# A change to a kernel

A Trainium2 kernel in raw Bass. Each change is traced through the code before it is run; then its result is given, and at the end why.

## The inputs

From the reference program:

~~~python
kernel_name = 'mk_conv_seq_d1_conv_nchw256_fca91c'
_drawn_inputs = setup_inputs
def setup_inputs(seed: int = 0):
    np.random.seed(seed)
    _w = jnp.asarray
    def _rec_inputs():
        import jax
        import jax.numpy as jnp
        _gk = jax.random.key(seed)
        x = -0.0002091 + 1 * jax.random.normal(jax.random.fold_in(_gk, 1), (32, 256, 56, 56), jnp.float32)
        return x
    x = _rec_inputs()
    def _L0_conv_setup():
        import jax, jax.numpy as jnp
        import numpy as np
        N, C, H, W = (32, 256, 56, 56)
        COUT = 256
        E = 4
        D = 64
        EPS = 1e-05
        def _batchnorm(x, scale, bias):
            m = jnp.mean(x, axis=(0, 2, 3), keepdims=True)
            v = jnp.var(x, axis=(0, 2, 3), keepdims=True)
            xn = (x - m) * jax.lax.rsqrt(v + EPS)
            return xn * scale[None, :, None, None] + bias[None, :, None, None]
        key = jax.random.key(seed)
        ks = jax.random.split(key, 8)
        x = jax.random.normal(ks[0], (N, C, H, W), dtype=jnp.float32)
        dw_w = jax.random.normal(ks[1], (C, 1, 3, 3), dtype=jnp.float32) * 0.1
        bn1_scale = jnp.ones((C,), jnp.float32)
        bn1_bias = jnp.zeros((C,), jnp.float32)
        proj_w = jax.random.normal(ks[2], (D, C), dtype=jnp.float32) * 0.05
        proj_b = jnp.zeros((D,), jnp.float32)
        prototypes = jax.random.normal(ks[3], (E, D), dtype=jnp.float32) * 0.02
        gamma = jnp.array(1.0, jnp.float32)
        expert_w = jax.random.normal(ks[4], (E, COUT, C), dtype=jnp.float32) * 0.05
        bn2_scale = jnp.ones((COUT,), jnp.float32)
        bn2_bias = jnp.zeros((COUT,), jnp.float32)
        return {'x': x, 'dw_w': dw_w, 'bn1_scale': bn1_scale, 'bn1_bias': bn1_bias, 'proj_w': proj_w, 'proj_b': proj_b, 'prototypes': prototypes, 'gamma': gamma, 'expert_w': expert_w, 'bn2_scale': bn2_scale, 'bn2_bias': bn2_bias}
    _L0_conv_all = _L0_conv_setup()
    _L0_conv_in = {k: v for k, v in _L0_conv_all.items() if k in ('dw_w', 'bn1_scale', 'bn1_bias', 'proj_w', 'proj_b', 'prototypes', 'gamma', 'expert_w', 'bn2_scale', 'bn2_bias', )}
    del _L0_conv_all
    return {
        "x": x,
        "L0_conv_dw_w": _L0_conv_in["dw_w"],
        "L0_conv_bn1_scale": _L0_conv_in["bn1_scale"],
        "L0_conv_bn1_bias": _L0_conv_in["bn1_bias"],
        "L0_conv_proj_w": _L0_conv_in["proj_w"],
        "L0_conv_proj_b": _L0_conv_in["proj_b"],
        "L0_conv_prototypes": _L0_conv_in["prototypes"],
        "L0_conv_gamma": _L0_conv_in["gamma"],
        "L0_conv_expert_w": _L0_conv_in["expert_w"],
        "L0_conv_bn2_scale": _L0_conv_in["bn2_scale"],
        "L0_conv_bn2_bias": _L0_conv_in["bn2_bias"],
    }
def setup_inputs(seed=0):
    import zlib
    import numpy as np
    out = dict(_drawn_inputs(seed))
    spreads = {'L0_conv_bn1_scale': (1.0, 0.2),
     'L0_conv_bn1_bias': (0.0, 0.1),
     'L0_conv_proj_b': (0.0, 0.676),
     'L0_conv_bn2_scale': (1.0, 0.2),
     'L0_conv_bn2_bias': (0.0, 0.1)}
    factors = {}
    for name, (base, spread) in spreads.items():
        noise = np.random.default_rng([zlib.crc32(name.encode()), seed]).standard_normal(out[name].shape)
        drawn = base * np.exp(spread * noise) if base else spread * noise
        out[name] = jnp.asarray(drawn.astype(out[name].dtype))
    for name, factor in factors.items():
        out[name] = (out[name] * factor).astype(out[name].dtype)
    return out
~~~

## The kernel

This version passes the check below. Parts that the changes do not touch are left out, as marked.

~~~python
from contextlib import ExitStack
import concourse.bass as bass
from concourse import mybir
fp32 = mybir.dt.float32
f32r = mybir.dt.float32r
ALU = mybir.AluOpType
ACT = mybir.ActivationFunctionType
AX = mybir.AxisListType
N, C, H, W = 32, 256, 56, 56
E, D, COUT = 4, 64, 256
EPS = 1e-5
P = 128
# ... lines 13 to 27 stand in the diff
SLOTS = 4
BANK = 512
BLOCKS = COUT // 32
def tap(dy, dx):
    return 3 * (dy + 1) + dx + 1
def span(d, n):
    return max(0, -d), min(n, n - d)
def wait(engine, sem, value):
    if isinstance(value, int) and value <= 0:
        return
    engine.wait_ge(sem, value)
def exists(unit):
    return not isinstance(unit, int) or unit >= 0
def build(nc, x, dw, bn1s, bn1b, projT, projb, proto, protoT, gamma, expT, bn2s, bn2b, out):
    conv = nc.dram_tensor("conv_scratch", (G, P, PIX), fp32, kind="Internal").ap()
# ... lines 43 to 53 stand in the diff
            return ctx.enter_context(nc.sbuf_tensor(name, shape, dt))
        def sem(name):
# ... lines 56 to 61 stand in the diff
        y32 = sb("y_full", [P, 2, G, CH])
        yh = sb("y_high", [P, SLOTS, G, CH], f32r)
        yl = sb("y_low", [P, SLOTS, G, CH], f32r)
        wload = yb[:, 0, 0:G * E * COUT].rearrange("p (k n) -> p k n", k=G)
        pload = yb[:, 1, 0:G * D].rearrange("p (k n) -> p k n", k=G)
# ... lines 67 to 74 left out
        logit_t = sb("logit_pixels", [P, TILES, 32])
        top = sb("top_logit", [P, TILES])
        centered = sb("centered", [P, 2, TILES, E])
        ex = sb("exps", [P, 2, TILES, E])
        total = sb("exp_sum", [P, TILES])
        inv_total = sb("exp_sum_inverse", [P, TILES])
# ... lines 81 to 92 stand in the diff
        block_mv = sb("block_mean_var", [P, BLOCKS, 2])
        block_st = sb("block_stats_out", [P, BLOCKS, 3])
        channel_st = sb("channel_stats", [P, G, 4, 3])
        bnp = sb("bn_params", [P, 4, G])
        mv = sb("mean_var", [P, G, 2])
# ... lines 98 to 104 left out
        pn2 = sb("prototype_norms", [P, 2])
        banks = [ctx.enter_context(nc.psum_tensor(f"bank{i}", [P, BANK], fp32)) for i in range(8)]
        expert_ps = [(banks[0], banks[1]), (banks[2], banks[3])]
        q_ps = banks[4]
# ... lines 109 to 118 stand in the diff
        cross_ready, q_ready = sem("q_cross_ready"), sem("q_ready")
        turned, top_ready = sem("logits_turned"), sem("top_ready")
# ... lines 121 to 127 stand in the diff
        q_done, qq_ready = sem("q_done"), sem("qq_ready")
        dist_done, logits_ready = sem("dist_done"), sem("logits_ready")
        centered_ready, exp_ready, gates_ready = sem("centered_ready"), sem("exp_ready"), sem("gates_ready")
        experts_done, mix_begun, mixed = sem("experts_done"), sem("mix_begun"), sem("mixed")
        transposed, mix_measured = sem("transposed"), sem("mix_measured")
        mix_out = [sem(f"mix_stored{i}") for i in range(SLOTS)]
        x_again = [sem(f"x_reloaded{i}") for i in range(RING)]
        mix_in = [sem(f"mix_reloaded{i}") for i in range(RING)]
# ... lines 136 to 153 stand in the diff
                sp.dma_start(qb[D:P, :], projb.rearrange("(p a) -> p a", a=1)).then_inc(params, 16)
                sp.dma_start(pload, projT.rearrange("(k p) d -> p k d", k=G)).then_inc(params, 16)
                sp.dma_start(wload, expT.rearrange("(k p) n -> p k n", k=G)).then_inc(params, 16)
                sp.wait_ge(cleared, 1)
# ... lines 158 to 183 stand in the diff
                    if not (last and j + SLOTS - 1 >= SLOTS):
                        wait(sp, y_high, c)
                        load_chunk(c + SLOTS - 1, (j + SLOTS - 1) % SLOTS)
                    sp.wait_ge(transposed, TILES * (c + 1))
                    for a in range(4):
                        sp.dma_start(mix_blocks[c, a], mo[32 * a:32 * a + 32, j // 2, :, j % 2]).then_inc(mix_out[j], 16)
            staged(sp, ITS2, body2)
# ... lines 191 to 206 stand in the diff
            for k in range(RING - 1):
                load_pair(k // G, k % G, k)
            def body3(it, last):
                for k in range(RING):
                    u = RING * it + k
                    ahead = k + RING - 1
                    slot = ahead % RING
                    sp.wait_ge(out_ready, u + 1)
                    sp.dma_start(out_units[u], yb[:, k, :]).then_inc(out_stored[k], 16)
# ... lines 216 to 227 stand in the diff
            def body2(it, last):
                for j in range(SLOTS):
                    c = SLOTS * it + j
                    pool.wait_ge(y_high, c + 1)
                    nc.gpsimd.tensor_tensor(yl[:, j], y32[:, j % 2], yh[:, j].bitcast(fp32),
                                            ALU.subtract).then_inc(y_low, 1)
            staged(pool, ITS2, body2)
        @block.scalar
# ... lines 236 to 278 stand in the diff
                if piece == 0:
                    act.wait_ge(conv_in[j % SLOTS], 16 * (it + 1 + j // SLOTS))
                    wait(act, y_low, c - 1)
                    wait(act, experts_done, 2 * TILES * (c - SLOTS + 1))
                g = piece // 2
                y = (y32[:, j % 2], yh[:, j % SLOTS])[piece % 2]
                done = nc.scalar.activation(y[:, g].rearrange("p (t a i) -> p a t i", t=TILES, i=32),
                                            cv[:, j % SLOTS, g].rearrange("p (a t i) -> p a t i", t=TILES, i=32),
                                            ACT.Relu,
                                            scale=aff[:, 0, 0, g:g + 1], bias=aff[:, 0, 1, g:g + 1])
                if piece == 3:
                    done.then_inc(y_high, 1)
            def cross(c, j):
                act.wait_ge(q_done, c + 1)
                wait(act, q_ready, c)
                nc.scalar.activation(q_cross[:, :], q_ps[D:P, :], ACT.Identity, bias=qb[D:P, :]).then_inc(cross_ready, 1)
            def square(c, j):
                act.wait_ge(q_ready, c + 1)
                nc.scalar.activation(qq[D:P, j % 2], qq[0:D, j % 2], ACT.Square).then_inc(qq_ready, 1)
            def logits(c, j):
                act.wait_ge(dist_done, c + 1)
                wait(act, centered_ready, c - 1)
                nc.scalar.activation(logit_rows[:, j % 2], q_ps[:, 0:P], ACT.Identity,
                                     scale=gam[:, 2:3], bias=pn2[:, 1:2]).then_inc(logits_ready, 1)
            def exps(c, j):
                act.wait_ge(centered_ready, c + 1)
                wait(act, gates_ready, c - 1)
                nc.scalar.activation(ex[:, j % 2], centered[:, j % 2], ACT.Exp).then_inc(exp_ready, 1)
            def begin_mix(c, j, t):
                if t == 0:
                    act.wait_ge(gates_ready, c + 1)
                act.wait_ge(experts_done, 2 * (TILES * c + t) + 1)
                wait(act, transposed, TILES * (c - 1) + t + 1)
                nc.scalar.activation(mix[:, t], expert_ps[t % 2][0][:, 0:COUT], ACT.Copy,
                                     scale=gate[:, j % 2, t, 0:1]).then_inc(mix_begun, 1)
# ... lines 314 to 320 left out
            def body2(it, last):
                for j in range(SLOTS):
                    c = SLOTS * it + j
                    more, two_more = not (last and j + 1 >= SLOTS), not (last and j + 2 >= SLOTS)
                    begin_mix(c, j, 0)
                    if more:
# ... lines 327 to 347 stand in the diff
                for k in range(RING):
# ... lines 349 to 374 stand in the diff
                wait(pe, logits_ready, c)
                passes = [(w, y, k) for k in range(G) for w, y in ((proj_for_high, yh), (proj_for_low, yl))]
                for i, (w, y, k) in enumerate(passes):
                    done = nc.tensor.matmul(q_ps[:, :], w[:, k, :], y[:, j % SLOTS, k, :],
                                            start=i == 0, stop=i == len(passes) - 1)
                done.then_inc(q_done, 1)
            def distances(c, j):
                pe.wait_ge(qq_ready, c + 1)
                pixels = qq[:, j % 2, :].rearrange("p (t a i) -> p a t i", t=TILES, i=32)
                for a in range(4):
                    done = nc.tensor.matmul(q_ps[32 * a:32 * a + 32, 0:P], to_dist[:, :], pixels[:, a],
                                            start=True, stop=True)
                done.then_inc(dist_done, 1)
            def experts(c, j, t):
                for half in range(2):
                    if half == 0:
                        wait(pe, expert_added, (E - 2) * (TILES * c + t - 2) + 1)
                    else:
                        wait(pe, mixed, TILES * c + t - 1)
                    passes = [(y, w, k) for k in range(G) for y, w in ((yh, wh), (yh, wl), (yl, wh))]
                    for i, (y, w, k) in enumerate(passes):
                        done = nc.tensor.matmul(expert_ps[t % 2][half][:, :], y[:, j, k, t * P:(t + 1) * P],
                                                w[:, k, half * BANK:(half + 1) * BANK],
                                                start=i == 0, stop=i == len(passes) - 1)
                    done.then_inc(experts_done, 1)
# ... lines 400 to 402 left out
            def body2(it, last):
                for j in range(SLOTS):
                    c = SLOTS * it + j
                    more = not (last and j + 1 >= SLOTS)
# ... lines 407 to 416 left out
        def _(dve):
            steps = [0]
            def then(instruction):
                instruction.then_inc(setup, 1)
                steps[0] += 1
                dve.wait_ge(setup, steps[0])
            nc.vector.memset(pro[:, :], 0.0)
            then(nc.vector.memset(to_dist[:, :], 0.0))
            nc.vector.memset(to_dist[D:P, 0:E], 1.0).then_inc(cleared, 1)
            dve.wait_ge(params, 16 * N_PARAM_DMAS)
            dve.wait_ge(ident_ready, 1)
            for whole, high, low in ((wload, wh[:, :, :], wl[:, :, :]),
                                     (pload[:, :, 0:D], proj_for_high[:, :, 0:D], proj_for_high[:, :, D:2 * D])):
                then(nc.vector.tensor_copy(high, whole))
# ... lines 431 to 474 stand in the diff
                norm_steps[0] += 1
                dve.wait_ge(norm_step, norm_steps[0])
            def normalise(n):
                nc.vector.tensor_scalar(var_eps[:, :], mv[:, :, 1], EPS, None, ALU.add).then_inc(var_ready, 1)
                dve.wait_ge(root_ready, n + 1)
                step(nc.vector.reciprocal(inverse[:, :], root_of[:, :]))
                step(nc.vector.tensor_tensor(newton[:, :], inverse[:, :], inverse[:, :], ALU.mult))
                step(nc.vector.tensor_tensor(newton[:, :], newton[:, :], var_eps[:, :], ALU.mult))
                step(nc.vector.tensor_scalar(newton[:, :], newton[:, :], -0.5, 1.5, ALU.mult, ALU.add))
                step(nc.vector.tensor_tensor(inverse[:, :], inverse[:, :], newton[:, :], ALU.mult))
                step(nc.vector.tensor_tensor(aff[:, n, 0], inverse[:, :], bnp[:, 2 * n], ALU.mult))
# ... lines 486 to 494 stand in the diff
                wait(dve, dist_done, c - 1)
                nc.vector.tensor_tensor(qq[0:D, j % 2], q_ps[0:D, :], q_cross[:, :], ALU.add).then_inc(q_ready, 1)
            def turn(c, j):
                dve.wait_ge(logits_ready, c + 1)
                wait(dve, centered_ready, c)
# ... lines 500 to 510 left out
            def sum_exps(c, j):
                dve.wait_ge(exp_ready, c + 1)
                wait(dve, gates_ready, c)
                nc.vector.tensor_reduce(out=total[:, :], in_=ex[:, j % 2], axis=AX.X,
                                        op=ALU.add).then_inc(total_ready, 1)
# ... lines 516 to 518 left out
            def gates(c, j):
                dve.wait_ge(inverse_ready, c + 1)
                wait(dve, mixed, TILES * (c - 1))
                nc.vector.tensor_tensor(gate[:, j % 2], ex[:, j % 2],
                                        inv_total[:, :].unsqueeze(2).broadcast_to([P, TILES, E]),
                                        ALU.mult).then_inc(gates_ready, 1)
            def add_expert(c, j, t, e):
                if e == 1:
                    dve.wait_ge(mix_begun, TILES * c + t + 1)
                else:
                    dve.wait_ge(expert_added, (E - 2) * (TILES * c + t) + e - 1)
# ... lines 530 to 543 left out
            def measure(c, it, j, t):
# ... lines 545 to 549 left out
                done = nc.vector.bn_stats(st2[:, pair, b, :], mo[:, pair, b].rearrange("p r q -> p (r q)"))
                if t == TILES - 1:
                    done.then_inc(mix_measured, 1)
            def aggregate(it):
                dve.wait_ge(mix_measured, SLOTS * (it + 1))
                nc.vector.tensor_scalar(st2_all[:, it, :, 0], st2[:, 0, :, 0], float(SLOTS), None, ALU.mult)
                for b in range(BLOCKS):
                    done = nc.vector.bn_aggr(body_mv[:, b, :], st2[:, :, b, :])
                done.then_inc(body_aggregated, 1)
                dve.wait_ge(body_aggregated, it + 1)
                nc.vector.tensor_copy(st2_all[:, it, :, 1], body_mv[:, :, 0])
                nc.vector.tensor_scalar(st2_all[:, it, :, 2], body_mv[:, :, 1], float(SLOTS * P), None,
                                        ALU.mult).then_inc(stats2_kept, 1)
# ... lines 563 to 565 left out
            def body2(it, last):
                for j in range(SLOTS):
                    c = SLOTS * it + j
                    more = not (last and j + 1 >= SLOTS)
# ... lines 570 to 586 left out
            staged(dve, ITS2, body2)
            transpose(CHUNKS - 1, ITS2 - 1, SLOTS - 1, TILES - 1)
            for j in range(2):
                for t in range(TILES):
# ... lines 591 to 603 stand in the diff
            def body3(it, last):
                for k in range(RING):
                    dve.wait_ge(x_again[k], 16 * (it + 1))
                    dve.wait_ge(mix_in[k], 16 * (it + 1))
# ... lines 608 to 614 stand in the diff
    from concourse.bass_utils import run_bass_kernel_spmd
    arr = {k.replace("L0_conv_", ""): np.asarray(v) for k, v in inputs.items()}
    laid = {
        "x": arr["x"],
        "dw": arr["dw_w"].reshape(C, 9),
# ... lines 620 to 633 left out
~~~

## The check

Each version is built for the chip and then run in the instruction-level simulator with its race detector on. The run must end, and the outputs must be finite and agree with the reference within bounds. A version can fail by a data race, a semaphore race, a deadlock, NaN or inf, wrong values, a read of memory that it has not written, or a refusal by the build. The simulator fills memory that was never written with NaN and refuses most reads of bytes that still belong to an earlier tile.

## Change 1, to the kernel above

~~~diff
--- before.py
+++ after.py
@@ -13,15 +13,20 @@
 G = C // P
 HW = H * W
 PIX = N * HW
-UNITS = N * G
-RING = 4
+IMAGES = 2
+BLOCKS0 = P // 32
+QUARTER = HW // 4
+Q_ROWS = H // 4
+SUB_ROWS = Q_ROWS // 2
 ROWS = 8
 PARTS = H // ROWS
 TAPS = [(dy, dx) for dy in (-1, 0, 1) for dx in (-1, 0, 1)]
-PE_TAPS = [[(0, 0), (-1, 0), (1, 0)], [(0, 0), (-1, 0), (1, 0), (0, -1)]]
+PE_TAPS = [[(0, 0)], [(0, 0), (-1, 0)]]
 DVE_TAPS = [[t for t in TAPS if t not in on_pe] for on_pe in PE_TAPS]
 MAX_PE_TAPS = max(map(len, PE_TAPS))
 HALF = HW // 2
+UNITS = N * G
+RING = 4
 TILES = 4
 CH = TILES * P
 CHUNKS = PIX // CH
@@ -43,11 +48,13 @@
     mixd = nc.dram_tensor("mixed_scratch", (G, P, PIX), fp32, kind="Internal").ap()
     x_units = x.rearrange("n (g p) h w -> (n g) p (h w)", g=G)
     out_units = out.rearrange("n (g p) h w -> (n g) p (h w)", g=G)
-    conv_units = conv.rearrange("g p (n q) -> n g p q", n=N)
+    conv_images = conv.rearrange("g p (n q) -> g n p q", n=N)
+    conv_quarters = conv.rearrange("g (b c) (n a q) -> g n b a c q", c=32, n=N, a=4)
     mix_units = mixd.rearrange("g p (n q) -> n g p q", n=N)
     conv_chunks = conv.rearrange("g p (c q) -> c p g q", q=CH)
     mix_blocks = mixd.rearrange("g (h i) (c a q) -> c a i (g h) q", i=32, a=4, q=P)
-    blocks_dram = nc.dram_tensor("block_stats", (P, BLOCKS * 3), fp32, kind="Internal").ap()
+    blocks_dram = [nc.dram_tensor(f"block_stats{n}", (P, blocks * 3), fp32, kind="Internal").ap()
+                   for n, blocks in enumerate((BLOCKS0, BLOCKS))]
     ctx = ExitStack()
     with ctx:
         def sb(name, shape, dt=fp32):
@@ -56,6 +63,11 @@
             return ctx.enter_context(nc.semaphore(name))
         xb = sb("x_ring", [P, RING, HW])
         yb = sb("conv_ring", [P, RING, HW])
+        stack = xb
+        conv1, x1 = yb[:, 0:IMAGES], yb[:, IMAGES:2 * IMAGES]
+        conv0 = sb("conv_blocks", [P, BLOCKS0, QUARTER])
+        stack_w = sb("stack_weights", [P, BLOCKS0, 3, 32])
+        stack_taps = sb("stack_taps", [P, BLOCKS0, 3])
         ring = xb[:, :, :].rearrange("p r q -> p (r q)")
         cv = ring[:, 0:SLOTS * G * CH].rearrange("p (s g q) -> p s g q", s=SLOTS, g=G)
         mo = ring[:, SLOTS * G * CH:2 * SLOTS * G * CH].rearrange("p (s b r q) -> p s b r q", s=2, b=BLOCKS, r=2)
@@ -81,12 +93,16 @@
         gate = sb("gates", [P, 2, TILES, E])
         mix = sb("mix_ring", [P, TILES, COUT])
         ident = sb("identity", [P, P])
-        diag = sb("tap_diagonals", [P, G, MAX_PE_TAPS, P])
-        taps = sb("taps", [P, G, 9])
-        halves = sb("half_sums", [P, RING, 2, 2])
-        unit_sum = sb("unit_sum", [P, RING])
-        minus_mean = sb("unit_minus_mean", [P, RING])
-        st1 = sb("stats1", [P, UNITS // RING, RING, 3])
+        diag = sb("tap_diagonals", [P, MAX_PE_TAPS, P])
+        taps = sb("taps", [P, 9])
+        halves = sb("half_sums", [P, IMAGES, 2, 2])
+        image_sum = sb("image_sum", [P, IMAGES])
+        minus_mean = sb("image_minus_mean", [P, IMAGES])
+        block_sum = sb("block_sum", [P, IMAGES, BLOCKS0])
+        block_minus_mean = sb("block_minus_mean", [P, IMAGES, BLOCKS0])
+        block_squares = sb("block_squares", [P, IMAGES, BLOCKS0])
+        st0 = sb("stats_group0", [P, N // IMAGES, IMAGES, BLOCKS0, 3])
+        st1 = sb("stats_group1", [P, N // IMAGES, IMAGES, 3])
         st2 = sb("stats2_now", [P, 2, BLOCKS, 6])
         body_mv = sb("body_mean_var", [P, BLOCKS, 2])
         st2_all = sb("stats2", [P, CHUNKS // SLOTS, BLOCKS, 3])
@@ -109,10 +125,17 @@
         params = sem("params_loaded")
         ident_cleared, ident_ready = sem("ident_cleared"), sem("ident_ready")
         cleared, norms_ready, weights_ready = sem("cleared"), sem("norms_ready"), sem("weights_ready")
-        x_in = [sem(f"x_loaded{i}") for i in range(RING)]
+        stack_cleared = sem("stack_cleared")
+        stack_in = [sem(f"stack_loaded{b}") for b in range(BLOCKS0)]
+        x1_in = [sem(f"x1_loaded{m}") for m in range(IMAGES)]
+        stack_done, stack_copied = sem("stack_done"), sem("stack_copied")
+        block_summed, block_mean, block_squared = sem("block_summed"), sem("block_mean"), sem("block_squared")
+        blocks_kept = sem("blocks_kept")
+        conv0_out = [sem(f"conv0_stored{b}") for b in range(BLOCKS0)]
+        conv1_out = [sem(f"conv1_stored{m}") for m in range(IMAGES)]
         setup, norm_step = sem("setup_steps"), sem("norm_steps")
-        tap_added, mean_ready = sem("tap_added"), sem("unit_mean_ready")
-        unit_summed, stats1_kept = sem("unit_summed"), sem("stats1_kept")
+        tap_added, mean_ready = sem("tap_added"), sem("image_mean_ready")
+        image_summed, stats1_kept = sem("image_summed"), sem("stats1_kept")
         junk_written = sem("junk_written")
         body_aggregated, stats2_kept = sem("body_aggregated"), sem("stats2_kept")
         blocks_out, blocks_in, blocks_ready = sem("block_stats_stored"), sem("block_stats_loaded"), sem("block_stats_ready")
@@ -121,7 +144,6 @@
         total_ready, inverse_ready, expert_added = sem("total_ready"), sem("inverse_ready"), sem("expert_added")
         part_done, part_copied = sem("conv_part_done"), sem("conv_part_copied")
         conv_ready = sem("conv_ready")
-        conv_out = [sem(f"conv_stored{i}") for i in range(RING)]
         var_ready, root_ready, norm_ready = sem("var_ready"), sem("root_ready"), sem("norm_ready")
         conv_in = [sem(f"conv_loaded{i}") for i in range(SLOTS)]
         y_high, y_low = sem("y_high"), sem("y_low")
@@ -136,18 +158,23 @@
         summed, out_ready = sem("residual_added"), sem("out_ready")
         out_stored = [sem(f"out_stored{i}") for i in range(RING)]
         block = ctx.enter_context(nc.Block())
-        ITS1, ITS2 = UNITS // RING, CHUNKS // SLOTS
-        N_PARAM_DMAS = 14
+        ITS1, ITS2, ITS3 = N // IMAGES, CHUNKS // SLOTS, UNITS // RING
+        N_PARAM_DMAS = 17
         def staged(engine, its, body):
             body(0, False)
             body(1, False)
             with engine.Fori(2, its - 1) as it:
                 body(it, False)
             body(its - 1, True)
+        def i_bank(b, half):
+            return 2 * (b % 2) + half
         @block.sync
         def _(sp):
             with nc.allow_non_contiguous_dma(reason="small parameters, once"):
-                sp.dma_start(taps[:, :, :], dw.rearrange("(g p) t -> p g t", g=G)).then_inc(params, 16)
+                sp.dma_start(taps[:, :], dw[P:C, :]).then_inc(params, 16)
+                for d in range(3):
+                    sp.dma_start(stack_taps[32 * d:32 * d + 32],
+                                 dw[0:P, 3 * d:3 * d + 3].rearrange("(b c) t -> c b t", c=32)).then_inc(params, 16)
                 sp.dma_start(gam[:, 0:1], gamma.partition_broadcast(P)).then_inc(params, 16)
                 for i, v in enumerate((bn1s, bn1b, bn2s, bn2b)):
                     sp.dma_start(bnp[:, i, :], v.rearrange("(g p) -> p g", g=G)).then_inc(params, 16)
@@ -158,26 +185,58 @@
                 sp.dma_start(to_dist[0:D, 0:E], protoT).then_inc(params, 16)
                 for j in range(4):
                     sp.dma_start(pro[32 * j:32 * j + E, :], proto).then_inc(params, 16)
-            def load_unit(n, g, slot):
-                sp.dma_start(xb[:, slot, :], x_units[n * G + g]).then_inc(x_in[slot], 16)
-            for k in range(RING - 1):
-                load_unit(k // G, k % G, k)
+            def load_block(n, b):
+                for d in range(3):
+                    h0, h1 = span(d - 1, H)
+                    sp.dma_start(stack[32 * d:32 * d + 32, b, h0 * W:h1 * W],
+                                 x_units[n * G, 32 * b:32 * b + 32, (h0 + d - 1) * W:(h1 + d - 1) * W]
+                                 ).then_inc(stack_in[b], 16)
+            def load_group1(n, m):
+                sp.dma_start(x1[:, m, :], x_units[n * G + 1]).then_inc(x1_in[m], 16)
+            def store_group1(n, m):
+                sp.wait_ge(conv_ready, n + 1)
+                sp.dma_start(conv_images[1, n], conv1[:, m, :]).then_inc(conv1_out[m], 16)
+            for b in range(BLOCKS0):
+                load_block(0, b)
+            load_group1(0, 0)
             def body1(it, last):
-                for k in range(RING):
-                    u = RING * it + k
-                    ahead = k + RING - 1
-                    if not (last and ahead >= RING):
-                        wait(sp, conv_ready, u)
-                        load_unit(2 * it + ahead // G, ahead % G, ahead % RING)
-                    sp.wait_ge(conv_ready, u + 1)
-                    sp.dma_start(conv_units[2 * it + k // G, k % G], yb[:, k, :]).then_inc(conv_out[k], 16)
+                for m in range(IMAGES):
+                    n = IMAGES * it + m
+                    more = not (last and m + 1 >= IMAGES)
+                    for b in range(BLOCKS0):
+                        sp.wait_ge(stack_copied, 2 * (BLOCKS0 * n + b + 1))
+                        for a in range(4):
+                            sp.dma_start(conv_quarters[0, n, b, a], conv0[32 * a:32 * a + 32, b, :]
+                                         ).then_inc(conv0_out[b], 16)
+                        if more:
+                            load_block(n + 1, b)
+                    if exists(n - 1):
+                        store_group1(n - 1, (m - 1) % IMAGES)
+                    if more:
+                        load_group1(n + 1, (m + 1) % IMAGES)
             staged(sp, ITS1, body1)
-            for k in range(RING):
-                sp.wait_ge(conv_out[k], 16 * ITS1)
+            store_group1(N - 1, IMAGES - 1)
+            def blocks_to_dram(n, blocks):
+                sp.wait_ge(blocks_ready, n + 1)
+                sp.dma_start(blocks_dram[n], block_st[:, 0:blocks, :].rearrange("p b s -> p (b s)")
+                             ).then_inc(blocks_out, 16)
+            def blocks_from_dram(n, blocks):
+                sp.wait_ge(blocks_out, 16 * (n + 1))
+                with nc.allow_non_contiguous_dma(reason="small, once"):
+                    for b in range(blocks):
+                        sp.dma_start(channel_st[32 * (b % 4):32 * (b % 4) + 32, b // 4],
+                                     blocks_dram[n][:, 3 * b:3 * b + 3].rearrange("(a i) s -> i a s", a=4)
+                                     ).then_inc(blocks_in, 16)
+            blocks_to_dram(0, BLOCKS0)
+            for b in range(BLOCKS0):
+                sp.wait_ge(conv0_out[b], 64 * N)
+            for m in range(IMAGES):
+                sp.wait_ge(conv1_out[m], 16 * ITS1)
             def load_chunk(c, slot):
                 sp.dma_start(cv[:, slot], conv_chunks[c]).then_inc(conv_in[slot], 16)
             for c in range(SLOTS - 1):
                 load_chunk(c, c)
+            blocks_from_dram(0, BLOCKS0)
             def body2(it, last):
                 for j in range(SLOTS):
                     c = SLOTS * it + j
@@ -191,16 +250,8 @@
             for j in range(SLOTS):
                 sp.wait_ge(mix_out[j], 64 * ITS2)
             sp.wait_ge(mix_measured, CHUNKS)
-            sp.wait_ge(blocks_ready, 1)
-            sp.dma_start(blocks_dram, block_st[:, :, :].rearrange("p b s -> p (b s)")).then_inc(blocks_out, 16)
-            sp.wait_ge(blocks_out, 16)
-            with nc.allow_non_contiguous_dma(reason="small, once"):
-                for h in range(4):
-                    for g in range(G):
-                        b = 4 * g + h
-                        sp.dma_start(channel_st[32 * h:32 * h + 32, g],
-                                     blocks_dram[:, 3 * b:3 * b + 3].rearrange("(a i) s -> i a s", a=4)
-                                     ).then_inc(blocks_in, 16)
+            blocks_to_dram(1, BLOCKS)
+            blocks_from_dram(1, BLOCKS)
             def load_pair(n, g, slot):
                 sp.dma_start(xb[:, slot, :], x_units[n * G + g]).then_inc(x_again[slot], 16)
                 sp.dma_start(yb[:, slot, :], mix_units[n, g]).then_inc(mix_in[slot], 16)
@@ -216,12 +267,15 @@
                     if not (last and ahead >= RING):
                         wait(sp, out_stored[slot], 16 * (it + ahead // RING))
                         load_pair(2 * it + ahead // G, ahead % G, slot)
-            staged(sp, ITS1, body3)
+            staged(sp, ITS3, body3)
             for k in range(RING):
-                sp.wait_ge(out_stored[k], 16 * ITS1)
+                sp.wait_ge(out_stored[k], 16 * ITS3)
         @block.gpsimd
         def _(pool):
             nc.gpsimd.memset(ident[:, :], 0.0).then_inc(ident_cleared, 1)
+            nc.gpsimd.memset(stack[0:32, :, 0:W], 0.0)
+            nc.gpsimd.memset(stack[64:96, :, HW - W:HW], 0.0)
+            nc.gpsimd.memset(stack[96:128, :, :], 0.0).then_inc(stack_cleared, 1)
             pool.wait_ge(ident_cleared, 1)
             nc.gpsimd.affine_select(out=ident[:, :], in_=ident[:, :], compare_op=ALU.not_equal, fill=1.0, base=0,
                                     pattern=[[-1, P]], channel_multiplier=1).then_inc(ident_ready, 1)
@@ -236,43 +290,71 @@
         def _(act):
             act.wait_ge(params, 16 * N_PARAM_DMAS)
             nc.scalar.activation(prosq[:, :], pro[:, :], ACT.Square, accum_out=pn2[:, 0:1]).then_inc(norms_ready, 1)
+            def copy_block(n, it, m, b):
+                wait(act, conv0_out[b], 64 * n)
+                wait(act, block_squared, BLOCKS0 * (n - 1) + b + 1)
+                for s_ in range(2):
+                    i = 2 * (BLOCKS0 * n + b) + s_
+                    act.wait_ge(stack_done, i + 1)
+                    size = SUB_ROWS * W
+                    nc.scalar.activation(conv0[:, b, s_ * size:(s_ + 1) * size], banks[i_bank(b, s_)][:, 0:size],
+                                         ACT.Copy).then_inc(stack_copied, 1)
+            def measure_block(n, m, b):
+                i = BLOCKS0 * n + b
+                if b == 0:
+                    wait(act, blocks_kept, n - 1)
+                act.wait_ge(stack_copied, 2 * (i + 1))
+                wait(act, block_squared, i)
+                nc.scalar.activation(junk0, conv0[:, b, :], ACT.Identity,
+                                     accum_out=block_sum[:, m, b:b + 1]).then_inc(block_summed, 1)
+                act.wait_ge(block_summed, i + 1)
+                nc.scalar.activation(block_minus_mean[:, m, b:b + 1], block_sum[:, m, b:b + 1], ACT.Copy,
+                                     scale=-1.0 / QUARTER).then_inc(block_mean, 1)
+                act.wait_ge(block_mean, i + 1)
+                nc.scalar.activation(junk0, conv0[:, b, :], ACT.Square, bias=block_minus_mean[:, m, b:b + 1],
+                                     accum_out=block_squares[:, m, b:b + 1]).then_inc(block_squared, 1)
+            def measure_image(n, m):
+                act.wait_ge(conv_ready, n + 1)
+                wait(act, stats1_kept, n - IMAGES + 1)
+                for h in range(2):
+                    wait(act, junk_written, 4 * n + h)
+                    nc.scalar.activation(junk1, conv1[:, m, h * HALF:(h + 1) * HALF], ACT.Identity,
+                                         accum_out=halves[:, m, 0, h:h + 1]).then_inc(junk_written, 1)
+                act.wait_ge(junk_written, 4 * n + 2)
+                nc.scalar.activation(image_sum[:, m:m + 1], halves[:, m, 0, 0:1], ACT.Identity,
+                                     bias=halves[:, m, 0, 1:2]).then_inc(image_summed, 1)
+                act.wait_ge(image_summed, n + 1)
+                nc.scalar.activation(minus_mean[:, m:m + 1], image_sum[:, m:m + 1], ACT.Copy,
+                                     scale=-1.0 / HW).then_inc(mean_ready, 1)
+                act.wait_ge(mean_ready, n + 1)
+                for h in range(2):
+                    wait(act, junk_written, 4 * n + 2 + h)
+                    nc.scalar.activation(junk1, conv1[:, m, h * HALF:(h + 1) * HALF], ACT.Square,
+                                         bias=minus_mean[:, m:m + 1],
+                                         accum_out=halves[:, m, 1, h:h + 1]).then_inc(junk_written, 1)
             def body1(it, last):
-                for k in range(RING):
-                    u = RING * it + k
-                    wait(act, conv_out[k], 16 * it)
-                    wait(act, stats1_kept, u - RING + 1)
+                for m in range(IMAGES):
+                    n = IMAGES * it + m
+                    for b in range(BLOCKS0):
+                        copy_block(n, it, m, b)
+                        measure_block(n, m, b)
+                        if b == 1 and exists(n - IMAGES):
+                            measure_image(n - IMAGES, m)
+                    wait(act, conv1_out[m], 16 * it)
+                    wait(act, junk_written, 4 * (n - 1))
                     for r in range(PARTS):
-                        act.wait_ge(part_done, PARTS * u + r + 1)
-                        nc.scalar.activation(yb[:, k, r * ROWS * W:(r + 1) * ROWS * W], banks[r][:, 0:ROWS * W],
-                                             ACT.Copy).then_inc(part_copied, 1)
-                    if exists(u - 1):
-                        measure_unit(u - 1, it if k else it - 1, (k - 1) % RING)
-            def measure_unit(u, it, k):
-                act.wait_ge(conv_ready, u + 1)
-                wait(act, stats1_kept, u - RING + 1)
-                for h in range(2):
-                    wait(act, junk_written, 4 * u + h)
-                    nc.scalar.activation(junk, yb[:, k, h * HALF:(h + 1) * HALF], ACT.Identity,
-                                         accum_out=halves[:, k, 0, h:h + 1]).then_inc(junk_written, 1)
-                act.wait_ge(junk_written, 4 * u + 2)
-                nc.scalar.activation(unit_sum[:, k:k + 1], halves[:, k, 0, 0:1], ACT.Identity,
-                                     bias=halves[:, k, 0, 1:2]).then_inc(unit_summed, 1)
-                act.wait_ge(unit_summed, u + 1)
-                nc.scalar.activation(minus_mean[:, k:k + 1], unit_sum[:, k:k + 1], ACT.Copy,
-                                     scale=-1.0 / HW).then_inc(mean_ready, 1)
-                act.wait_ge(mean_ready, u + 1)
-                for h in range(2):
-                    act.wait_ge(junk_written, 4 * u + 2 + h)
-                    nc.scalar.activation(junk, yb[:, k, h * HALF:(h + 1) * HALF], ACT.Square,
-                                         bias=minus_mean[:, k:k + 1],
-                                         accum_out=halves[:, k, 1, h:h + 1]).then_inc(junk_written, 1)
-            junk = y32[:, :, :, :].rearrange("p a g q -> p (a g q)")[:, 0:HALF]
+                        act.wait_ge(part_done, PARTS * n + r + 1)
+                        nc.scalar.activation(conv1[:, m, r * ROWS * W:(r + 1) * ROWS * W],
+                                             banks[4 + r % 4][:, 0:ROWS * W], ACT.Copy).then_inc(part_copied, 1)
+            junk0 = mix[:, :, :].rearrange("p t n -> p (t n)")[:, 0:QUARTER]
+            junk1 = y32[:, :, :, :].rearrange("p a g q -> p (a g q)")[:, 0:HALF]
             act.wait_ge(weights_ready, 1)
             staged(act, ITS1, body1)
+            for m in range(IMAGES):
+                measure_image(N - IMAGES + m, m)
             def root(n):
                 act.wait_ge(var_ready, n + 1)
                 nc.scalar.activation(root_of[:, :], var_eps[:, :], ACT.Sqrt).then_inc(root_ready, 1)
-            measure_unit(UNITS - 1, ITS1 - 1, RING - 1)
             root(0)
             act.wait_ge(norm_ready, 1)
             def relu(c, it, j, piece):
@@ -327,21 +409,20 @@
                         cross(c + 1, j + 1)
                     if two_more:
                         relu(c + 2, it, j + 2, 0)
+                        relu(c + 2, it, j + 2, 1)
                     if more:
                         square(c + 1, j + 1)
                     begin_mix(c, j, 1)
                     if two_more:
-                        relu(c + 2, it, j + 2, 1)
+                        relu(c + 2, it, j + 2, 2)
                     if more:
                         logits(c + 1, j + 1)
                     begin_mix(c, j, 2)
                     if two_more:
-                        relu(c + 2, it, j + 2, 2)
+                        relu(c + 2, it, j + 2, 3)
                     if more:
                         exps(c + 1, j + 1)
                     begin_mix(c, j, 3)
-                    if two_more:
-                        relu(c + 2, it, j + 2, 3)
             staged(act, ITS2, body2)
             root(1)
             def body3(it, last):
@@ -349,26 +430,45 @@
                     act.wait_ge(summed, RING * it + k + 1)
                     nc.scalar.activation(yb[:, k, :], yb[:, k, :], ACT.Relu,
                                          bias=aff[:, 1, 1, k % G:k % G + 1]).then_inc(out_ready, 1)
-            staged(act, ITS1, body3)
+            staged(act, ITS3, body3)
         @block.tensor
         def _(pe):
             pe.wait_ge(weights_ready, 1)
+            pe.wait_ge(stack_cleared, 1)
+            def stacked(n, b, s_):
+                i = 2 * (BLOCKS0 * n + b) + s_
+                wait(pe, stack_copied, i - 3)
+                sums = banks[i_bank(b, s_)][:, 0:SUB_ROWS * W].rearrange("p (h w) -> p h w", w=W)
+                image = stack[:, b, :].rearrange("p (h w) -> p h w", w=W)
+                for d, dx in enumerate((0, -1, 1)):
+                    w0, w1 = span(dx, W)
+                    for a in range(4):
+                        h0 = a * Q_ROWS + s_ * SUB_ROWS
+                        done = nc.tensor.matmul(sums[32 * a:32 * a + 32, :, w0:w1], stack_w[:, b, dx + 1, :],
+                                                image[:, h0:h0 + SUB_ROWS, w0 + dx:w1 + dx],
+                                                start=d == 0, stop=d == 2)
+                done.then_inc(stack_done, 1)
+            def diagonal(n, m, r):
+                wait(pe, part_copied, PARTS * n + r - 3 if r >= 4 else PARTS * (n - 1) + (r + 5 if r < 3 else 4))
+                image = x1[:, m, :].rearrange("p (h w) -> p h w", w=W)
+                sums = banks[4 + r % 4][:, 0:ROWS * W].rearrange("p (h w) -> p h w", w=W)
+                for i, (dy, dx) in enumerate(PE_TAPS[m]):
+                    (h0, h1), (w0, w1) = span(dy, H), span(dx, W)
+                    h0, h1 = max(h0, r * ROWS), min(h1, (r + 1) * ROWS)
+                    done = nc.tensor.matmul(sums[:, h0 - r * ROWS:h1 - r * ROWS, w0:w1], diag[:, i, :],
+                                            image[:, h0 + dy:h1 + dy, w0 + dx:w1 + dx],
+                                            start=i == 0, stop=i == len(PE_TAPS[m]) - 1)
+                done.then_inc(part_done, 1)
             def body1(it, last):
-                for k in range(RING):
-                    u = RING * it + k
-                    pe.wait_ge(x_in[k], 16 * (it + 1))
-                    image = xb[:, k, :].rearrange("p (h w) -> p h w", w=W)
+                for m in range(IMAGES):
+                    n = IMAGES * it + m
+                    for b in range(BLOCKS0):
+                        pe.wait_ge(stack_in[b], 48 * (n + 1))
+                        for s_ in range(2):
+                            stacked(n, b, s_)
+                    pe.wait_ge(x1_in[m], 16 * (it + 1))
                     for r in range(PARTS):
-                        wait(pe, part_copied, PARTS * (u - 1) + r + 1)
-                        sums = banks[r][:, 0:ROWS * W].rearrange("p (h w) -> p h w", w=W)
-                        for i, (dy, dx) in enumerate(PE_TAPS[k % G]):
-                            (h0, h1), (w0, w1) = span(dy, H), span(dx, W)
-                            h0, h1 = max(h0, r * ROWS), min(h1, (r + 1) * ROWS)
-                            done = nc.tensor.matmul(sums[:, h0 - r * ROWS:h1 - r * ROWS, w0:w1],
-                                                    diag[:, k % G, i, :],
-                                                    image[:, h0 + dy:h1 + dy, w0 + dx:w1 + dx],
-                                                    start=i == 0, stop=i == len(PE_TAPS[k % G]) - 1)
-                        done.then_inc(part_done, 1)
+                        diagonal(n, m, r)
             staged(pe, ITS1, body1)
             def project(c, j):
                 pe.wait_ge(y_low, c + 1)
@@ -431,44 +531,53 @@
                 nc.vector.tensor_tensor(low, whole, high.bitcast(fp32), ALU.subtract)
             nc.vector.memset(proj_for_low[:, :, 0:D].bitcast(fp32), 0.0)
             nc.vector.tensor_copy(proj_for_low[:, :, D:2 * D], pload[:, :, 0:D])
+            nc.vector.memset(st0[:, :, :, :, 0], float(QUARTER))
             nc.vector.memset(st1[:, :, :, 0], float(HW))
-            nc.vector.memset(block_st[:, :, 0], float(CHUNKS * P))
+            then(nc.vector.memset(stack_w[:, :, :, :], 0.0))
             nc.vector.tensor_scalar(to_dist[0:D, 0:E], to_dist[0:D, 0:E], -2.0, None, ALU.mult)
             then(nc.vector.tensor_scalar(gam[:, 1:2], gam[:, 0:1], -1.0, None, ALU.mult))
             then(nc.vector.tensor_tensor(gam[:, 2:3], gam[:, 0:1], gam[:, 1:2], ALU.min))
             dve.wait_ge(norms_ready, 1)
             nc.vector.tensor_tensor(pn2[:, 1:2], pn2[:, 0:1], gam[:, 2:3], ALU.mult)
-            for g in range(G):
-                for i, (dy, dx) in enumerate(PE_TAPS[g]):
-                    done = nc.vector.tensor_scalar(diag[:, g, i, :], ident[:, :],
-                                                   taps[:, g, tap(dy, dx):tap(dy, dx) + 1], None, ALU.mult)
+            for d in range(3):
+                own = slice(32 * d, 32 * d + 32)
+                for b in range(BLOCKS0):
+                    for dx in range(3):
+                        nc.vector.tensor_scalar(stack_w[own, b, dx, :], ident[own, own],
+                                                stack_taps[own, b, dx:dx + 1], None, ALU.mult)
+            for i, (dy, dx) in enumerate(max(PE_TAPS, key=len)):
+                done = nc.vector.tensor_scalar(diag[:, i, :], ident[:, :], taps[:, tap(dy, dx):tap(dy, dx) + 1],
+                                               None, ALU.mult)
             done.then_inc(weights_ready, 1)
             def body1(it, last):
-                for k in range(RING):
-                    u = RING * it + k
-                    dve.wait_ge(part_copied, PARTS * (u + 1))
-                    image = xb[:, k, :].rearrange("p (h w) -> p h w", w=W)
-                    sums = yb[:, k, :].rearrange("p (h w) -> p h w", w=W)
-                    between = [len(DVE_TAPS[i % G]) - 1 for i in range(RING)]
-                    for i, (dy, dx) in enumerate(DVE_TAPS[k % G]):
+                between = [len(taps_) - 1 for taps_ in DVE_TAPS]
+                for m in range(IMAGES):
+                    n = IMAGES * it + m
+                    dve.wait_ge(part_copied, PARTS * (n + 1))
+                    image = x1[:, m, :].rearrange("p (h w) -> p h w", w=W)
+                    sums = conv1[:, m, :].rearrange("p (h w) -> p h w", w=W)
+                    for i, (dy, dx) in enumerate(DVE_TAPS[m]):
                         if i:
-                            dve.wait_ge(tap_added, sum(between) * it + sum(between[:k]) + i)
+                            dve.wait_ge(tap_added, sum(between) * it + sum(between[:m]) + i)
                         (h0, h1), (w0, w1) = span(dy, H), span(dx, W)
                         onto = sums[:, h0:h1, w0:w1]
                         done = nc.vector.scalar_tensor_tensor(
                             out=onto, in0=image[:, h0 + dy:h1 + dy, w0 + dx:w1 + dx],
-                            scalar=taps[:, k % G, tap(dy, dx):tap(dy, dx) + 1], in1=onto,
-                            op0=ALU.mult, op1=ALU.add)
-                        done.then_inc(tap_added if i < between[k] else conv_ready, 1)
-                    if exists(u - 1):
-                        keep_unit(u - 1, it if k else it - 1, (k - 1) % RING)
-            def keep_unit(u, it, k):
-                dve.wait_ge(junk_written, 4 * (u + 1))
-                nc.vector.tensor_scalar(st1[:, it, k, 1:2], minus_mean[:, k:k + 1], -1.0, None, ALU.mult)
-                nc.vector.tensor_tensor(st1[:, it, k, 2:3], halves[:, k, 1, 0:1], halves[:, k, 1, 1:2],
+                            scalar=taps[:, tap(dy, dx):tap(dy, dx) + 1], in1=onto, op0=ALU.mult, op1=ALU.add)
+                        done.then_inc(tap_added if i < between[m] else conv_ready, 1)
+                    keep_blocks(n, it, m)
+                    if exists(n - IMAGES):
+                        keep_image(n - IMAGES, it - 1, m)
+            def keep_blocks(n, it, m):
+                dve.wait_ge(block_squared, BLOCKS0 * (n + 1))
+                nc.vector.tensor_scalar(st0[:, it, m, :, 1], block_minus_mean[:, m, :], -1.0, None, ALU.mult)
+                nc.vector.tensor_copy(st0[:, it, m, :, 2], block_squares[:, m, :]).then_inc(blocks_kept, 1)
+            def keep_image(n, it, m):
+                dve.wait_ge(junk_written, 4 * (n + 1))
+                nc.vector.tensor_scalar(st1[:, it, m, 1:2], minus_mean[:, m:m + 1], -1.0, None, ALU.mult)
+                nc.vector.tensor_tensor(st1[:, it, m, 2:3], halves[:, m, 1, 0:1], halves[:, m, 1, 1:2],
                                         ALU.add).then_inc(stats1_kept, 1)
             staged(dve, ITS1, body1)
-            keep_unit(UNITS - 1, ITS1 - 1, RING - 1)
             norm_steps = [0]
             def step(instruction):
                 instruction.then_inc(norm_step, 1)
@@ -486,9 +595,22 @@
                 step(nc.vector.tensor_tensor(newton[:, :], mv[:, :, 0], aff[:, n, 0], ALU.mult))
                 nc.vector.tensor_tensor(aff[:, n, 1], bnp[:, 2 * n + 1], newton[:, :],
                                         ALU.subtract).then_inc(norm_ready, 1)
-            dve.wait_ge(stats1_kept, UNITS)
-            for g in range(G):
-                step(nc.vector.bn_aggr(mv[:, g, :], st1[:, :, :, :].rearrange("p i (n g) s -> p (i n) g s", g=G)[:, :, g]))
+            def combine_blocks(stats, blocks, count):
+                for b in range(blocks):
+                    done = nc.vector.bn_aggr(block_mv[:, b, :], stats(b))
+                step(done)
+                nc.vector.memset(block_st[:, 0:blocks, 0], float(count))
+                nc.vector.tensor_copy(block_st[:, 0:blocks, 1], block_mv[:, 0:blocks, 0])
+                nc.vector.tensor_scalar(block_st[:, 0:blocks, 2], block_mv[:, 0:blocks, 1], float(count), None,
+                                        ALU.mult).then_inc(blocks_ready, 1)
+            dve.wait_ge(blocks_kept, N)
+            combine_blocks(lambda b: st0[:, :, :, b, :].rearrange("p i m s -> p (i m) s"), BLOCKS0, N * QUARTER)
+            for m in range(IMAGES):
+                keep_image(N - IMAGES + m, ITS1 - 1, m)
+            dve.wait_ge(stats1_kept, N)
+            step(nc.vector.bn_aggr(mv[:, 1, :], st1[:, :, :, :].rearrange("p i m s -> p (i m) s")))
+            dve.wait_ge(blocks_in, 16 * BLOCKS0)
+            step(nc.vector.bn_aggr(mv[:, 0, :], channel_st[:, 0]))
             normalise(0)
             def sum_q(c, j):
                 dve.wait_ge(cross_ready, c + 1)
@@ -591,13 +713,8 @@
                     measure(CHUNKS + j, ITS2, j, t)
             aggregate(ITS2 - 1)
             dve.wait_ge(stats2_kept, ITS2)
-            for b in range(BLOCKS):
-                done = nc.vector.bn_aggr(block_mv[:, b, :], st2_all[:, :, b, :])
-            step(done)
-            nc.vector.tensor_copy(block_st[:, :, 1], block_mv[:, :, 0])
-            nc.vector.tensor_scalar(block_st[:, :, 2], block_mv[:, :, 1], float(CHUNKS * P), None,
-                                    ALU.mult).then_inc(blocks_ready, 1)
-            dve.wait_ge(blocks_in, 16 * 4 * G)
+            combine_blocks(lambda b: st2_all[:, :, b, :], BLOCKS, CHUNKS * 32 * TILES)
+            dve.wait_ge(blocks_in, 16 * (BLOCKS0 + BLOCKS))
             for g in range(G):
                 step(nc.vector.bn_aggr(mv[:, g, :], channel_st[:, g]))
             normalise(1)
@@ -608,7 +725,7 @@
                     nc.vector.scalar_tensor_tensor(out=yb[:, k, :], in0=yb[:, k, :],
                                                    scalar=aff[:, 1, 0, k % G:k % G + 1], in1=xb[:, k, :],
                                                    op0=ALU.mult, op1=ALU.add).then_inc(summed, 1)
-            staged(dve, ITS1, body3)
+            staged(dve, ITS3, body3)
 def kernel(**inputs):
     import numpy as np
     import concourse.bacc as bacc
~~~

### Trace

1. Hunks in order.
- Constants: `IMAGES`=2, `BLOCKS0`=4, `QUARTER`=784, `Q_ROWS`=14, `SUB_ROWS`=7; `PE_TAPS` shrinks to 1 and 2 taps.
- DRAM views `conv_images`, `conv_quarters`; `blocks_dram` becomes two tensors.
- `stack = xb`; `conv1`, `x1` alias `yb` slots 0:2 and 2:4; new `conv0`, `stack_w`, `stack_taps`.
- `diag`, `taps`, `st1` reshaped; new `block_sum`, `block_minus_mean`, `block_squares`, `st0`.
- New semaphores `stack_*`, `x1_in`, `block_*`, `conv0_out`, `conv1_out`; `conv_out` removed.
- `N_PARAM_DMAS` 14 to 17, `i_bank`, tap DMAs.
- SP phase 1 rewritten; block statistics helpers; `ITS3`.
- Pool memsets of `stack`.
- ACT: `copy_block`, `measure_block`, `measure_image`; `junk0` on `mix`; relu pieces moved.
- PE: `stacked` on banks 0-3, `diagonal` on banks 4-7.
- DVE: weights, `body1`, `keep_*`, `combine_blocks`.

2. Counts. Three `stack_taps` DMAs are added, 14+3=17. `load_block` gives 48 per block, matching `48 * (n + 1)`; four stores give `64 * n`. `blocks_in` is 64 after phase 1 and 64+128=192 at the end, equal to `16 * (BLOCKS0 + BLOCKS)`. `CHUNKS * 32 * TILES` equals `CHUNKS * P`.

3. Space. `conv0` adds 12544 B, `stack_w` 1536 B, `st0` 1536 B; `diag` drops from 4096 to 1024 B. Net growth is about 12 KiB per partition. Lines 67-74 and 98-104 are left out, so no total can be formed.

4. Prologue of `stack`. `load_block(0, b)` with d=0 writes partitions 0:32 from column 56 on; the memset covers 0:56. With d=2 it writes 64:96 up to column 3080; the memset covers 3080:3136. Partitions 96:128 are only memset. The bytes are disjoint. Only the third memset raises `stack_cleared`; the first two are covered by queue order alone. The Trainium skill, GPSIMD Engine Reference, warns that consecutive Pool instructions are no barrier between cores, but states that an instruction completes when all eight cores are done and that each core takes its share in turn. This read is probably ordered; it stays a small doubt.

5. `x1` prologue. `load_group1(0, 0)` writes `yb` slot 2 with no wait. `wload` and `pload` sit in slots 0 and 1, so no overlap. `conv1` overwrites slots 0 and 1 on ACT after `act.wait_ge(weights_ready, 1)`, raised by the last DVE setup instruction.

6. `stack` reuse. `load_block(n + 1, b)` follows `stack_copied >= 2 * (BLOCKS0 * n + b + 1)`; for n=0, b=0 that is 2, and those copies waited `stack_done` 1 and 2, so the PE reads of block 0 are over. `stack_in[b]` cannot pass 48(n+1) early, since the next loads are issued only after PE passed that wait.

7. Banks 0-3. For i=4 (b=2, half 0, bank 0) the wait is `stack_copied >= 1`, the copy of i=0 from bank 0. For i=8 (n=1, bank 0) it is 5, the copy of i=4. In `stacked`, each quadrant a gets `start` on d=0 (dx=0, all 56 columns, 392 fp32), then two accumulations. The Trainium skill, PSUM — Partial Sum Buffer, says a first matmul clears bits only on the quadrants it writes, so the four groups stay independent. All use the same 128 rows, so no row tiles collide.

8. Banks 4-7. `banks[4 + r % 4]`: r=4 waits 7n+1, the copy of r=0. r=0 of image 1 waits 5, the copy of r=4. r=2 waits 7, the copy of r=6. r=3 waits 4, the copy of r=3. Each matches the bank's last user.

9. `conv0` reuse. `copy_block` waits `conv0_out[b] >= 64 * n` and `block_squared >= 4(n-1)+b+1`, the last reader. `junk0` writes chain through `block_squared` and `block_mean`. `block_minus_mean[:, m]` is guarded by `blocks_kept >= n - 1`, which is `keep_blocks(n-2)`, same m.

10. `conv1` reuse. Image n=2, m=0, it=1: `conv1_out[0] >= 16` is the store of image 0; `junk_written >= 4` is `measure_image(0)`. `store_group1(n - 1)` waits `conv_ready >= n`. Ordered.

11. Is `x1` reloaded while DVE still reads it? At trip n, `load_group1(n + 1, (m + 1) % 2)` overwrites image n-1's slot. It follows `store_group1(n - 1)` with `conv_ready >= n`, raised by the last DVE tap of image n-1; PE's reads lie before through `part_copied`. For n=0 slot 3 is fresh. Last trip n=31 loads nothing.

12. Deadlock. SP at trip n waits `stack_copied` for image n, then `conv_ready >= n`. DVE image n-1 needs `part_copied` of n-1 and, before it, `keep_image(n-4)` and `keep_blocks(n-2)`, all produced earlier on ACT. `measure_image(n-2)` needs `stats1_kept >= n-3`, which is `keep_image(n-4)`, run in DVE trip n-2 after `junk_written >= 4(n-3)`. DVE trip n-2 also runs `keep_blocks(n-2)`, fine. ACT's wait `conv1_out` for image n-2 is issued in SP trip n-1. In the tail, `measure_image(30)` needs `stats1_kept >= 29`, from DVE trip 30; `measure_image(31)` needs 30, from trip 31. `combine_blocks` needs `blocks_kept >= 32`, independent of those. No cycle appears.

13. Values. Partition block d holds x shifted by dy=d-1 with taps 3d..3d+2, and `stack_w[:, b, dx + 1]` picks dx. Rows 96:128 of `stack_w` are zero over zeroed data. `diag` holds (0,0), (-1,0); `PE_TAPS[0]` is its prefix, and DVE adds the other 8 or 7 (`between` 7, 6). `conv_quarters[0, n, b, a]` takes quadrant a. `channel_st[32b+i, 0, a]` reads partition 32a+i, block b. Counts 784 and 32×784 are right.

14. Phase hand-over. `cv` overwrites `stack` after `conv0_out[b] >= 64 * N`, which follows all stacked matmuls. `mo` is written much later. `mix` replaces `junk0` after `norm_ready`, downstream of `blocks_kept`. Phase 2 PE use of banks 0-4 follows `y_low`, hence `norm_ready`. `channel_st` and `block_st` rewrites follow long semaphore chains through `norm_ready`.

15. New same-engine neighbours on DVE. `memset(stack_w)` has `then`. In `combine_blocks` the three writes hit different columns, and the reads of `block_mv` follow `step(done)`. Memsets of `st0`, `st1` are followed by `then`. `ident[own, own]` and its pointer scalar start on the same partition.

16. Moved relus. Piece 1 for c+2 now sits beside piece 0, under the piece-0 waits `y_low >= c+1` and `experts_done >= 8(c-1)`; pieces write different tensors or groups. `y_high` rises earlier, before `begin_mix(c, j, 3)`. SP's `wait(sp, y_high, c)` still guards the `cv` slot. Every wait on `y_high` only moves toward satisfaction.

17. Weighing. No fault follows from the printed lines. The riskiest new access is the reload of `x1`, closed by `sp.wait_ge(conv_ready, n + 1)` in `store_group1`. Remaining doubts are SBUF space, the first two Pool memsets, and loop-variable expressions in `wait`. The forecast is a pass.

Verdict before the run: it passes the check (chance of passing: 66 in 100).

### Result

The version failed with a data race.

~~~text
RaceCondition: Serialization hazard (Pool instruction with Q7 core 4 writing SBUF partitions 64-79 then Pool instruction with Q7 core 0 writing SBUF partitions 64-79): the earlier instruction is Pool instruction #5 and engine Pool is only synchronized with Pool instructions through #4 when the current instruction issues; two Q7 cores both reading, or both writing, the same 16 SBUF partitions at the same time can corrupt data and hang the Pool engine (seen on trn2 hardware). Make the Pool engine wait for the earlier instruction's completion before it issues the current one.
Earlier instruction:
I-1034 :  PL Memset out=[dt.float32@identity_set:[[128, 128], [1, 128]]] mode=Const constant=0  update:S[ident_cleared]++1
Current instruction:
I-1036 :  PL Memset out=[dt.float32@x_ring_set+805896:[[12544, 32], [3136, 4], [1, 56]]] mode=Const constant=0 
~~~

## Trying a fix

The message pairs Pool instruction #5, `nc.gpsimd.memset(ident[:, :], 0.0)`, where core 4 writes partitions 64-79, with a later memset in which core 0 writes them. Its offset 805896 is 64 * 12544 + 3080, and 3080 is `HW - W`: the added memset of `stack[64:96, :, HW - W:HW]`. Cores are counted from its start partition 64. `pool.wait_ge(ident_cleared, 1)` stands only after the three stack memsets. The memset of `stack[96:128, :, :]` makes the same slip, and the 128-partition `affine_select` meets both offset memsets again without a wait on them. One repair is a Pool wait before and after the offset memsets. Moving the existing wait up supplies the first; each stack memset then raises `stack_cleared`, and Pool and PE wait for 3, so every memset is counted.

~~~diff
--- before.py
+++ after.py
@@ -274,8 +274,9 @@
         def _(pool):
             nc.gpsimd.memset(ident[:, :], 0.0).then_inc(ident_cleared, 1)
-            nc.gpsimd.memset(stack[0:32, :, 0:W], 0.0)
-            nc.gpsimd.memset(stack[64:96, :, HW - W:HW], 0.0)
+            pool.wait_ge(ident_cleared, 1)
+            nc.gpsimd.memset(stack[0:32, :, 0:W], 0.0).then_inc(stack_cleared, 1)
+            nc.gpsimd.memset(stack[64:96, :, HW - W:HW], 0.0).then_inc(stack_cleared, 1)
             nc.gpsimd.memset(stack[96:128, :, :], 0.0).then_inc(stack_cleared, 1)
-            pool.wait_ge(ident_cleared, 1)
+            pool.wait_ge(stack_cleared, 3)
             nc.gpsimd.affine_select(out=ident[:, :], in_=ident[:, :], compare_op=ALU.not_equal, fill=1.0, base=0,
                                     pattern=[[-1, P]], channel_multiplier=1).then_inc(ident_ready, 1)
@@ -435,5 +436,5 @@
         def _(pe):
             pe.wait_ge(weights_ready, 1)
-            pe.wait_ge(stack_cleared, 1)
+            pe.wait_ge(stack_cleared, 3)
             def stacked(n, b, s_):
                 i = 2 * (BLOCKS0 * n + b) + s_
~~~

Each change of start partition on Pool now has a completed wait before it, and the three stack memsets touch disjoint partitions. The count is 1+1+1=3, and no wait forms a cycle, because those memsets depend only on `ident_cleared`. No space is added. The first fault stopped the run during setup, so a hidden fault in the rewritten first phase is the main risk; its printed waits and counts recount cleanly, which makes a pass likely. Chance of passing: 80 in 100.

The patched version passed the check.

The pass confirms the repair: Pool waits stand on both sides of the `stack` memsets, and nothing printed needs the same mend; the patched version was not run on a chip. It gives up their overlap with the `ident` memset and with `affine_select`. The forecast's "Each change of start partition on Pool now has a completed wait before it" is false: none stands between the three memsets, whose partitions are disjoint. The count of 3 on PE was not tested alone.

## Why change 1 failed

The deciding rule comes from the message: two Q7 cores must not both write, or both read, the same 16 partitions at once, even in different tensors. `stack[0:32]` starts at partition 0 and so keeps its own cores.

The Trainium skill, GPSIMD Engine Reference, says consecutive Pool instructions are no barrier. Before the change, the `ident_cleared` wait directly followed the `ident` memset, and both Pool instructions there started at partition 0. The message says that such a pair can corrupt data and hang the Pool engine, as seen on trn2 hardware; no version was run on a chip.

The trace in hindsight. Step 4 reached the new Pool memsets but tested only byte overlap with `load_block` and whether `stack_cleared` covers PE's read: "This read is probably ordered; it stays a small doubt." It leaned on "each core takes its share in turn" without asking which core's share a partition is when an operand starts at 64 or 96. "The bytes are disjoint" is true, but it compares the memsets only with the loads. It never paired them with the preceding `ident` memset or with the `affine_select` behind them. Step 15 looked at "same-engine neighbours on DVE" only.

The printed diff showed the risk: three instructions inserted between `memset(ident[:, :], 0.0)` and `pool.wait_ge(ident_cleared, 1)`, two of them starting away from partition 0. The cited page's warning about consecutive Pool instructions should have kept that pair open. Step 17 said "No fault follows from the printed lines", which is false. It listed "the first two Pool memsets" as a doubt for the wrong reason, and wrongly called the reload of `x1` the riskiest new access. The counts in steps 2, 3, 7, 8, 12 and 16 recount correctly, and the patched version passed with them unchanged.

To carry over. When a change adds a GpSimd compute instruction, count its cores from the start partition of each operand. Where an earlier or later Pool instruction has a different core writing the same 16 partitions while this one writes them, or a different core reading them while this one reads them, even in another tensor, check that Pool waits for the first to complete before it issues the second. A read of bytes that a different core wrote needs the same wait. Instructions that give those partitions to the same core, or that touch disjoint partitions, do not need it for this hazard.
